# A change to a kernel

A Trainium2 kernel in raw Bass. Each change is traced through the code before it is run; then its result is given, and at the end why.

## The inputs

From the reference program:

~~~python
kernel_name = 'mk_cond_resid_d4_seqx_r4_0424c8'
~~~

The reference program's inputs, by name, type and shape:

~~~text
x: float32 [8, 512, 256]
itok_B_0_2: int32 [8]
itok_B_0_30: int32 [8]
itok_B_0_7: int32 [8]
condB_zX: float32 [8]
condB_zY: float32 [8]
condB_zR: float32 [8]
L0_cond_W1: float32 [256, 64]
L0_cond_b1: float32 [64]
L0_cond_v: float32 [64]
L1_cond_W: float32 [32, 256, 256]
L1_cond_b: float32 [32, 256]
L2_cond_wi: float32 [1024, 256]
L2_cond_wo: float32 [256, 1024]
L2_cond_common_wi_a: float32 [16, 256]
L2_cond_common_wi_b: float32 [1024, 16]
L2_cond_common_wo_a: float32 [16, 1024]
L2_cond_common_wo_b: float32 [256, 16]
L2_cond_experts_wi_a: float32 [8, 16, 256]
L2_cond_experts_wi_b: float32 [8, 1024, 16]
L2_cond_experts_wo_a: float32 [8, 16, 1024]
L2_cond_experts_wo_b: float32 [8, 256, 16]
~~~

## The kernel

This version passes the check below. Parts that the changes do not touch are left out, as marked.

~~~python
from contextlib import ExitStack
import concourse.bass as bass
from concourse import mybir
F32 = mybir.dt.float32
F32R = mybir.dt.float32r
BF16 = mybir.dt.bfloat16
I32 = mybir.dt.int32
ALU = mybir.AluOpType
ACT = mybir.ActivationFunctionType
ds = bass.ds
P = 128
B, S, D = 8, 512, 256
A = 64
F = 1024
C = D // P
J = S // P
KF = F // P
LORA_ALPHA = 2.0
RC = 16
ND = D + 2
NCAT, NEXP = 31, 8
XR = 4
Q = 32
NEG = -1e30
CF_ID, CF_TOK = 0, P
CF_LO, CF_SIGN = CF_TOK + J, CF_TOK + J + 2 + 1
CF_CLO, CF_CSIGN, CF_PICK = CF_SIGN + 3, CF_SIGN + 3 + B, CF_SIGN + 3 + 2 * B
CF_N = CF_PICK + J
CB_ID, CB_LO, CB_UP = 0, P, 2 * P
CB_MASK = 3 * P
CB_HOT = CB_MASK + 3 * J
CB_CSEL = CB_HOT + B
CB_N = CB_CSEL + P
GROUPS = [range(0, 2), range(2, B)]
EX = P + 1
WS = 4
EARLY = 6
ALPHA_N = D + F
BETA_N = F + D
# ... lines 40 to 43 left out
def build(nc, xT_d, xn_d, cf_d, cb_d, typeq_d, types_d, ids_d, z_d, w1_d, b1v_d, wc_d, bc_d, wi_d, wo_d,
          la_common_d, la_expert_d, lb_common_d, lb_expert_d, out_d):
    with ExitStack() as ctx:
        def sb(name, shape, dt=F32):
            return ctx.enter_context(nc.sbuf_tensor(name, shape, dt))
        def bank(name):
            return ctx.enter_context(nc.psum_tensor(name, [P, S], F32))
        def sem(name):
            return ctx.enter_context(nc.semaphore(name))
        cf = sb("cf", [P, CF_N])
        cb = sb("cb", [P, CB_N], BF16)
        typeq_i = sb("typeq_i", [P, 1], I32)
        types_i = sb("types_i", [P, B], I32)
# ... lines 57 to 66 left out
        cnt = sb("cnt", [P, B, J])
        z = sb("z", [P, 3, B])
        zc = sb("zc", [P, 3, B])
        w1 = sb("w1", [P, C, A])
        b1v = sb("b1v", [A, 2])
        sel = sb("sel", [P, B, P], BF16)
        diagmask = sb("diagmask", [P, B, P], BF16)
        diagterm = sb("diagterm", [P, 2, B, P], BF16)
        m3 = [sb(f"m3{g}", [P, S + J], BF16) for g in range(2)]
        scol = [sb(f"scol{g}", [P, J, 3 * Q]) for g in range(2)]
        e_in = sb("e_in", [P, 2, B, J])
        e_all = sb("e_all", [P, 2, B, J])
        lowest = sb("lowest", [P, 1])
        blockmax = sb("blockmax", [P, 2, J])
        maxcol = sb("maxcol", [P, 2, 1])
        maxtmp = sb("maxtmp", [P, J])
        coef = [sb(f"coef{g}", [P, S], F32R) for g in range(2)]
        e4_hi = sb("e4_hi", [P, J * EX], F32R)
        e4_lo = sb("e4_lo", [P, J * EX], F32R)
        cs = sb("cs", [P, ND], F32R)
        scratch = sb("scratch", [P, 4 * C * S])
        tanhT = sb("tanhT", [A, 2, S])
        xn = sb("xn", [P, 2, J, D])
        h_hi = sb("h_hi", [P, J, ND], F32R)
        h_lo = sb("h_lo", [P, J, ND], F32R)
# ... lines 92 to 118 left out
        x3 = sb("x3", [P, C, S])
        x3_next = sb("x3_next", [P, C, S])
        xT = scratch[:, :].rearrange("p (r c s) -> p r c s", r=XR, c=C)
        t_lin, t_quad, t_y, t_out = (xT[:, i] for i in range(4))
        rowbuf = [x2[:, :, :, :].rearrange("p a c s -> p (a c) s"), scratch[:, 0:4 * S].rearrange("p (a s) -> p a s", a=4)]
        negmax = sb("negmax", [3 * Q, S + J])
        rest = sb("rest", [3 * Q, S + J])
        mid = sb("mid", [3 * Q, S + J], BF16)
        xb = [bank("xb0"), bank("xb1")]
        tb_ = ctx.enter_context(nc.psum_tensor("tb", [P, C, S], F32))
        ob = ctx.enter_context(nc.psum_tensor("ob", [P, C, S], F32))
        rb = [bank("rb0"), bank("rb1")]
        names = """ld_cf ld_cb ld_small ld_w1 ld_wi ld_wo ld_common ld_xn ld_wc ld_lora ld_ids
        proj_mm score_mm turned tanh_done scol_done sel_done m3_done srow_used
        spread_mm e_in_done e_done coef_raw_done coef_hi_done coef_done
        carry_mm logit_mm num_mm turn_mm l1_mm fold_mm hid_mm out_mm
        h_hi_done exp_done c_hi_done x1_hi_done x2_done x2_hi_done hid_hi_done w_hi_done lin_done wc_hi_done
        h_lo_done e4_hi_done e4_lo_done c_done p_hi_done p_lo_done x1_done x1_lo_done x2_lo_done hid_lo_done w_sum_done
        x3_done quad_done out_done dve_step den_step prod_done
        zeros_done e4_zero ones_done lora_hi_done lora_done wc_res_done wc_lo_done w_lo_done srow_step y_done near_done shifted diag_step diag_done types_done stored""".split()
        s = {n: sem(n) for n in names}
        ld_xT = [sem(f"ld_xT{i}") for i in range(XR)]
        block = ctx.enter_context(nc.Block())
        FOLDS = [("wi", 0, 0), ("wi", 1, 0), ("wo", 0), ("wo", 1), ("wi", 0, 1), ("wi", 1, 1), ("wo", 2), ("wo", 3)]
        NFOLD = len(FOLDS)
        fold_at = {f: i for i, f in enumerate(FOLDS)}
        LORA = [(slice(0, D), slice(0, F)), (slice(D, D + F), slice(F, F + D))]
        def group(n):
            return 0 if isinstance(n, int) and n in GROUPS[0] else 1
        def spread(e4):
            return e4[:, :].rearrange("p (j x) -> p j x", x=EX)[:, :, 0:P:J]
        def wfold(f, part):
# ... lines 151 to 153 left out
        def near_features(eng, b):
            eng.wait_ge(s["shifted"], 4 * 16 * (b + 1))
            for c in range(C):
                eng.tensor_tensor(x3_next[:, c, :], x3_next[:, c, :], x3[:, 1 - c, :], ALU.add).then_inc(s["near_done"], 1)
        def product(eng, b):
            eng.wait_ge(s["lin_done"], b + 1)
            eng.tensor_tensor(t_lin, t_lin, x3[:, :, :], ALU.mult).then_inc(s["prod_done"], 1)
        @block.sync
        def _(sp):
            def load_xT(b):
                if b >= XR:
                    sp.wait_ge(s["proj_mm"], b - XR + 1)
                sp.dma_start(xT[:, b % XR], xT_d[b]).then_inc(ld_xT[b % XR], 16)
            def load_xn(n, slot):
                if not (isinstance(n, int) and n < 2):
                    sp.wait_ge(s["h_hi_done"], n)
                    sp.wait_ge(s["x1_done"], J * (n - 1))
                sp.dma_start(xn[:, ds(slot, 1)], xn_d[ds(n, 1)].rearrange("b p j d -> p b j d")).then_inc(s["ld_xn"], 16)
            def load_wc(n, slot):
                cat = sp.value_load(ids[0:1, ds(n, 1)], min_val=0, max_val=NCAT)
                need(sp, s["x2_done"], C * (n - 1))
                need(sp, s["wc_lo_done"], n)
                sp.dma_start(wc_raw[:, :, :], wc_d[ds(cat, 1)].rearrange("e p c d -> (e p) c d")).then_inc(s["ld_wc"], 16)
                sp.dma_start(bc[:, ds(slot, 1)], bc_d[ds(cat, 1)].rearrange("e p c -> p e c")).then_inc(s["ld_wc"], 16)
            def load_lora(n):
                expert = sp.value_load(ids[0:1, ds(n + B, 1)], min_val=0, max_val=NEXP - 1)
                need(sp, s["lora_done"], 4 * n)
                for raw, expert_d in ((la_raw, la_expert_d), (lb_raw, lb_expert_d)):
                    sp.dma_start(raw[4 * RC:, :], expert_d[ds(expert, 1)].rearrange("e r n -> (e r) n")).then_inc(s["ld_lora"], 16)
            load_xT(0)
            sp.dma_start(w1[:, :, :], w1_d).then_inc(s["ld_w1"], 16)
            sp.dma_start(b1v[:, :], b1v_d).then_inc(s["ld_w1"], 16)
            sp.dma_start(types_i[:, :], types_d).then_inc(s["ld_small"], 16)
            sp.dma_start(typeq_i[:, :], typeq_d).then_inc(s["ld_small"], 16)
            sp.dma_start(cb[:, :], cb_d).then_inc(s["ld_cb"], 16)
            load_xT(1)
            sp.dma_start(cf[:, :], cf_d).then_inc(s["ld_cf"], 16)
            sp.dma_start(z[:, :, :], z_d).then_inc(s["ld_small"], 16)
            sp.dma_start(ids[:, :], ids_d).then_inc(s["ld_ids"], 16)
            load_xT(2)
            load_xT(3)
            load_xn(0, 0)
            load_xT(4)
            for raw, common_d in ((la_raw, la_common_d), (lb_raw, lb_common_d)):
                sp.dma_start(raw[0:4 * RC, :], common_d).then_inc(s["ld_common"], 16)
            sp.wait_ge(s["ld_ids"], 16)
            load_lora(0)
            load_xT(5)
            sp.dma_start(wi[:, :, :], wi_d).then_inc(s["ld_wi"], 16)
            sp.dma_start(wo[:, :, :], wo_d).then_inc(s["ld_wo"], 16)
            load_wc(0, 0)
            load_xT(6)
            load_xT(7)
            sp.wait_ge(s["ld_xn"], 16)
            load_xn(1, 1)
            def shift(b):
                sp.wait_ge(s["x3_done"], b + 1)
                for half, to, at in ((0, slice(1, P), slice(0, P - 1)), (0, slice(0, 1), slice(0, 1)),
                                     (1, slice(0, P - 1), slice(1, P)), (1, slice(P - 1, P), slice(P - 1, P))):
                    sp.dma_start(x3_next[to, half, :], x3[at, 1 - half, :]).then_inc(s["shifted"], 16)
            def store(n):
                sp.wait_ge(s["out_done"], n + 1)
                sp.dma_start(out_d[ds(n, 1)].rearrange("b p c s -> (b p) c s"), t_out).then_inc(s["stored"], 16)
            def step(b, l3=True, xn_left=True):
                slot = b & 1
                load_lora(b + 1)
                if l3:
                    shift(b - 1)
                load_wc(b + 1, 1 - slot)
                if xn_left:
                    load_xn(b + 2, slot)
                if l3:
                    store(b - 1)
# ... lines 227 to 233 left out
            store(B - 1)
            sp.wait_ge(s["stored"], 16 * B)
        @block.tensor
        def _(pe):
            def split_matmul(out, w_hi, w_lo, x_hi, x_lo, first, last):
                pe.matmul(out, w_hi, x_hi, start=first, stop=False)
                pe.matmul(out, w_hi, x_lo, start=False, stop=False)
                return pe.matmul(out, w_lo, x_hi, start=False, stop=last)
            def project(b):
                pe.wait_ge(ld_xT[b % XR], 16 * (b // XR + 1))
                if b >= 2:
                    pe.wait_ge(s["scol_done"], b - 1)
                for c in range(C):
                    mm = pe.matmul(rb[b % 2][0:A, :], w1[:, c, :], xT[:, b % XR, c, :], start=c == 0, stop=c == C - 1)
                mm.then_inc(s["proj_mm"], 1)
            def score(b):
                pe.wait_ge(s["tanh_done"], b + 1)
                for j in range(J):
                    mm = pe.matmul(rb[b % 2][:, j:j + 1], tanhT[:, b % 2, j * P:(j + 1) * P], b1v[:, 1:2],
                                   start=True, stop=True)
                mm.then_inc(s["score_mm"], 1)
            def score_rows(g):
                pe.wait_ge(s["scol_done"], GROUPS[g].stop)
                if g:
                    pe.wait_ge(s["w_sum_done"], EARLY)
                for j in range(J):
                    mm = pe.transpose(tb_[0:3 * Q, 0, j * P:(j + 1) * P], scol[g][:, j, :], cf[:, CF_ID:CF_ID + P])
                mm.then_inc(s["turned"], 1)
            def spread_maxima(g):
                pe.wait_ge(s["m3_done"], g + 1)
                if g:
                    pe.wait_ge(s["x2_done"], C * 2)
                else:
                    pe.wait_ge(s["sel_done"], 1)
                blocks = m3[g][:, S:S + J]
                for b in GROUPS[g]:
                    pe.matmul(xb[1][:, b * J:(b + 1) * J], sel[:, b, :], blocks, start=True, stop=True)
                pe.matmul(xb[1][:, B * J:(B + 1) * J], cb[:, CB_CSEL:CB_CSEL + P], blocks, start=True, stop=True)
                pe.matmul(xb[0][:, :], cb[:, CB_CSEL:CB_CSEL + P], m3[g][:, 0:S], start=True, stop=True)\
                    .then_inc(s["spread_mm"], 1)
            def carry_sums(n):
                need(pe, s["x2_done"], C * n)
                if isinstance(n, int) and n == 0:
                    pe.wait_ge(s["ones_done"], 2)
                if isinstance(n, int) and n in (0, 2):
                    pe.wait_ge(s["coef_raw_done"], group(n) + 1)
                pe.wait_ge(s["e4_lo_done"], n + 1)
                pe.wait_ge(s["h_hi_done"], n + 1)
                pe.wait_ge(s["h_lo_done"], n + 1)
                for j in range(J):
                    cols = slice(j * P, (j + 1) * P)
                    mm = split_matmul(xb[0][:, 0:ND], e4_hi[:, cols], e4_lo[:, cols], h_hi[:, j, :], h_lo[:, j, :],
                                      j == 0, j == J - 1)
                mm.then_inc(s["carry_mm"], 1)
            def logits(n):
                need(pe, s["x2_done"], C * n)
                if isinstance(n, int) and n in (0, 2):
                    pe.wait_ge(s["e_in_done"], group(n) + 1)
                if isinstance(n, int) and n == 0:
                    pe.wait_ge(s["diag_done"], 1)
                pe.matmul(xb[1][:, :], sel[:, ds(n, 1), :].rearrange("p o m -> p (o m)"), m3[group(n)][:, 0:S],
                          start=True, stop=False)
                pe.matmul(xb[1][:, :], cb[:, CB_ID:CB_ID + P], diagmask[:, ds(n, 1), :].broadcast_to([P, J, P]),
                          start=False, stop=True).then_inc(s["logit_mm"], 1)
            def pool_block(n, j):
                if j == 0:
# ... lines 300 to 311 left out
            def turn(n, j):
                pe.wait_ge(s["x1_done"], J * n + j + 1)
                if j == 0:
                    pe.wait_ge(s["w_sum_done"], 2 if isinstance(n, int) and n == 0 else NFOLD * n + NFOLD // 2)
                for c in range(C):
                    mm = pe.transpose(tb_[:, c, j * P:(j + 1) * P], x1n[:, j, c * P:(c + 1) * P], cf[:, CF_ID:CF_ID + P])
                mm.then_inc(s["turn_mm"], 1)
            def layer1(n):
                pe.wait_ge(s["x1_hi_done"], n + 1)
                pe.wait_ge(s["x1_lo_done"], n + 1)
                pe.wait_ge(s["wc_hi_done"], n + 1)
                pe.wait_ge(s["wc_lo_done"], n + 1)
                for co in range(C):
                    for c in range(C):
                        cols = slice(co * P, (co + 1) * P)
                        mm = split_matmul(xb[co][:, :], wc_hi[:, c, cols], wc_lo[:, c, cols], x1_hi[:, c, :], x1_lo[:, c, :],
                                          c == 0, c == C - 1)
                    mm.then_inc(s["l1_mm"], 1)
            def fold(n, f):
                i = fold_at[f]
                if i in (0, 2):
                    pe.wait_ge(s["lora_done"], 4 * n + i + 2)
                first = isinstance(n, int) and n == 0
                if i in ((2, 3) if first else (NFOLD // 2, NFOLD // 2 + 1)):
                    pe.wait_ge(s["x1_lo_done"], n + 1)
                elif first and i < 2:
                    pe.wait_ge(s["srow_used"], 1)
                else:
                    pe.wait_ge(s["w_sum_done"], NFOLD * n + i - 1)
                    if first and i == EARLY:
                        pe.wait_ge(s["srow_used"], 2)
                if f[0] == "wi":
                    mm = pe.matmul(tb_[:, i % 2, :], la[:, f[1] * P:(f[1] + 1) * P], lb[:, f[2] * S:(f[2] + 1) * S],
                                   start=True, stop=True)
                else:
                    for k in range(2):
                        kf = 2 * f[1] + k
                        mm = pe.matmul(tb_[:, i % 2, k * D:(k + 1) * D], la[:, D + kf * P:D + (kf + 1) * P], lb[:, F:F + D],
                                       start=True, stop=True)
                mm.then_inc(s["fold_mm"], 1)
            def hidden(b, k):
                if isinstance(b, int) and b == 0 and k < 2:
                    pe.wait_ge(s["scol_done"], B - 1 + k)
                if k == 0:
                    pe.wait_ge(s["x2_hi_done"], C * (b + 1))
                    pe.wait_ge(s["x2_lo_done"], C * (b + 1))
                if k % (KF // 2) == 0:
                    ready = NFOLD * b + fold_at[("wi", 1, k // (KF // 2))] + 1
                    pe.wait_ge(s["w_hi_done"], ready)
                    pe.wait_ge(s["w_lo_done"], ready)
                need(pe, s["hid_lo_done"], KF * b + k - 1)
                for c in range(C):
                    cols = slice(k * P, (k + 1) * P)
                    mm = split_matmul(rb[k % 2][:, :], wi_hi[:, c, cols], wi_lo[:, c, cols], x2_hi[:, c, :], x2_lo[:, c, :],
                                      c == 0, c == C - 1)
                mm.then_inc(s["hid_mm"], 1)
            def output(b, k):
                if k == 0:
                    need(pe, s["x3_done"], b)
                if k % 2 == 0:
                    ready = NFOLD * b + fold_at[("wo", k // 2)] + 1
                    pe.wait_ge(s["w_hi_done"], ready)
                    pe.wait_ge(s["w_lo_done"], ready)
                pe.wait_ge(s["hid_hi_done"], KF * b + k + 1)
                pe.wait_ge(s["hid_lo_done"], KF * b + k + 1)
                for c in range(C):
                    cols = slice(c * P, (c + 1) * P)
                    mm = split_matmul(ob[:, c, :], wo_hi[:, k, cols], wo_lo[:, k, cols], hid_hi[:, k % 2, :],
                                      hid_lo[:, k % 2, :], k == 0, k == KF - 1)
                mm.then_inc(s["out_mm"], 1)
            def keep_warm(count):
                for _ in range(count):
                    pe.matmul(ob[:, 0, :], e4_lo[:, 0:P], e4_lo[:, 0:S], start=True, stop=True)
            pe.wait_ge(s["e4_zero"], 2)
            keep_warm(7)
            pe.wait_ge(s["ld_w1"], 32)
            project(0)
            project(1)
            score(0)
            score(1)
            pe.wait_ge(s["ld_cf"], 16)
            score_rows(0)
            project(2)
            project(3)
            score(2)
            score(3)
            spread_maxima(0)
            project(4)
            carry_sums(0)
            logits(0)
            score(4)
            fold(0, FOLDS[0])
            fold(0, FOLDS[1])
            project(5)
            for j in range(J):
                pool_block(0, j)
            score(5)
            for j in range(J):
                turn(0, j)
            project(6)
            layer1(0)
            fold(0, FOLDS[2])
            fold(0, FOLDS[3])
            score(6)
            project(7)
            def step(b):
                n = b + 1
                hidden(b, 0)
                if isinstance(b, int) and b == 0:
                    fold(0, FOLDS[4])
                    fold(0, FOLDS[5])
                    score(7)
                    score_rows(1)
                hidden(b, 1)
                fold(b, FOLDS[6])
                fold(b, FOLDS[7])
                carry_sums(n)
                logits(n)
                output(b, 0)
                hidden(b, 2)
                output(b, 1)
                hidden(b, 3)
                output(b, 2)
                fold(n, FOLDS[0])
                fold(n, FOLDS[1])
                hidden(b, 4)
                pool_block(n, 0)
                pool_block(n, 1)
                output(b, 3)
                fold(n, FOLDS[2])
                fold(n, FOLDS[3])
                pool_block(n, 2)
                hidden(b, 5)
                pool_block(n, 3)
                output(b, 4)
                for j in range(J):
                    turn(n, j)
                hidden(b, 6)
                output(b, 5)
                hidden(b, 7)
                layer1(n)
                fold(n, FOLDS[4])
                fold(n, FOLDS[5])
                output(b, 6)
                output(b, 7)
                if isinstance(b, int) and b == 0:
                    spread_maxima(1)
# ... lines 459 to 472 left out
        def _(act):
            def split_h(n):
                act.wait_ge(s["ld_xn"], 16 * (n + 1))
                need(act, s["num_mm"], J * n)
                act.activation(h_hi[:, :, 0:D], xn[:, ds(n & 1, 1)].rearrange("p o j d -> p (o j) d"),
                               ACT.Copy).then_inc(s["h_hi_done"], 1)
            def exps(n):
                act.wait_ge(s["logit_mm"], n + 1)
                need(act, s["p_lo_done"], n)
                for l in range(J):
                    act.activation(p_raw[:, 0, l * P:(l + 1) * P], xb[1][:, l * P:(l + 1) * P], ACT.Exp,
                                   bias=scol[group(n)][:, l, ds(n, 1)]).then_inc(s["exp_done"], 1)
            def round_carry(n):
                act.wait_ge(s["carry_mm"], n + 1)
                need(act, s["num_mm"], J * n)
                act.activation(cs[:, :], xb[0][:, 0:ND], ACT.Copy,
                               scale=cf[:, ds(n + CF_CSIGN, 1)]).then_inc(s["c_hi_done"], 1)
            def spread_exps(g):
                act.wait_ge(s["e_in_done"], g + 1)
# ... lines 492 to 495 left out
                act.activation(coef[g][:, :], p_raw[:, 1, :], ACT.Copy,
                               scale=cf[:, CF_SIGN + 2:CF_SIGN + 3]).then_inc(s["coef_hi_done"], 1)
            def split_x1(n):
                act.wait_ge(s["turn_mm"], J * (n + 1))
                need(act, s["l1_mm"], C * n)
                act.activation(x1_hi[:, :, :], tb_[:, :, :], ACT.Copy).then_inc(s["x1_hi_done"], 1)
            def bias_x2(n):
                need(act, s["x3_done"], n - 1)
                for c in range(C):
                    act.wait_ge(s["l1_mm"], C * n + c + 1)
                    act.activation(x2[:, ds(n & 1, 1), c, :].rearrange("p o s -> p (o s)"), xb[c][:, :], ACT.Identity,
                                   bias=bc[:, ds(n & 1, 1), c]).then_inc(s["x2_done"], 1)
            def split_wc(n):
                act.wait_ge(s["wc_res_done"], 2 * (n + 1))
                need(act, s["l1_mm"], C * n)
                act.activation(wc_hi[:, :, :], wc_raw[:, :, :], ACT.Copy).then_inc(s["wc_hi_done"], 1)
            def round_lora(n, g):
                if g == 0:
                    act.wait_ge(s["ld_lora"], 2 * 16 * (n + 1))
                need(act, s["fold_mm"], NFOLD * n - 2 + 2 * g)
                for i, cols in enumerate(LORA[g]):
                    part, raw = ((la, la_raw), (lb, lb_raw))[i]
                    act.activation(part[:, cols], raw[:, cols], ACT.Copy,
                                   scale=cf[:, CF_SIGN + i:CF_SIGN + i + 1]).then_inc(s["lora_hi_done"], 1)
            def relu_hidden(b, k):
                act.wait_ge(s["hid_mm"], KF * b + k + 1)
                need(act, s["out_mm"], KF * b + k - 1)
                act.activation(hid_hi[:, k % 2, :], rb[k % 2][:, :], ACT.Relu).then_inc(s["hid_hi_done"], 1)
            def split_w(n, i):
                act.wait_ge(s["w_sum_done"], NFOLD * n + i + 1)
                used = KF * n - (KF // 2 if i < NFOLD // 2 else 0)
                need(act, s["hid_mm"] if FOLDS[i][0] == "wi" else s["out_mm"], used)
                act.activation(wfold(FOLDS[i], "hi"), w_sum[:, i % WS, :], ACT.Copy).then_inc(s["w_hi_done"], 1)
            def linear(b):
                act.wait_ge(s["x3_done"], b + 1)
                need(act, s["quad_done"], b)
                if isinstance(b, int) and b == 0:
                    act.wait_ge(s["m3_done"], 2)
                act.activation(t_lin, x3[:, :, :], ACT.Identity, bias=zc[:, 1, ds(b, 1)],
                               scale=zc[:, 2, ds(b, 1)]).then_inc(s["lin_done"], 1)
            def tanh(b):
                act.wait_ge(s["proj_mm"], b + 1)
                if b >= 2:
                    act.wait_ge(s["score_mm"], b - 1)
                act.activation(tanhT[:, b % 2, :], rb[b % 2][0:A, :], ACT.Tanh, bias=b1v[:, 0:1]).then_inc(s["tanh_done"], 1)
            act.wait_ge(s["ld_w1"], 32)
            tanh(0)
            tanh(1)
            split_h(0)
            act.wait_ge(s["ld_cf"], 16)
            tanh(2)
            tanh(3)
            act.wait_ge(s["ld_common"], 2 * 16)
            round_lora(0, 0)
            round_lora(0, 1)
            spread_exps(0)
            tanh(4)
            round_carry(0)
            exps(0)
            tanh(5)
            split_w(0, 0)
            split_w(0, 1)
            split_wc(0)
            split_x1(0)
            tanh(6)
            bias_x2(0)
            split_w(0, 2)
            split_w(0, 3)
            tanh(7)
            split_w(0, 4)
            split_w(0, 5)
            split_h(1)
            def step(b, last=False, h_left=True):
                n = b + 1
                first = isinstance(b, int) and b == 0
                relu_hidden(b, 0)
                relu_hidden(b, 1)
                if not first:
                    linear(b - 1)
                split_w(b, 6)
                split_w(b, 7)
                if last:
                    for k in range(2, KF):
                        relu_hidden(b, k)
                    return
                round_carry(n)
                exps(n)
                relu_hidden(b, 2)
                round_lora(n, 0)
                relu_hidden(b, 3)
                round_lora(n, 1)
                relu_hidden(b, 4)
                split_w(n, 0)
                split_w(n, 1)
                split_wc(n)
                relu_hidden(b, 5)
                split_w(n, 2)
                split_w(n, 3)
                split_x1(n)
                relu_hidden(b, 6)
                if h_left:
                    split_h(n + 1)
                relu_hidden(b, 7)
                bias_x2(n)
                split_w(n, 4)
                split_w(n, 5)
                if first:
                    spread_exps(1)
# ... lines 604 to 611 left out
        def _(v):
            steps = [0]
            def link(ins):
                ins.then_inc(s["dve_step"], 1)
                steps[0] += 1
                v.wait_ge(s["dve_step"], steps[0])
            def scores_in(b):
                g = group(b)
                v.wait_ge(s["score_mm"], b + 1)
                src = rb[b % 2][:, 0:J].rearrange("p (j o) -> p j o", o=1).broadcast_to([P, J, 3])
                v.tensor_copy(scol[g][:, :, b:b + 2 * Q + 1:Q], src).then_inc(s["scol_done"], 1)
            def types_masks():
                v.wait_ge(s["ld_small"], 48)
                link(v.tensor_copy(types[:, :], types_i[:, :]))
                for col in range(2):
                    link(v.tensor_scalar(batc[:, col], types[:, :], float(col), None, ALU.is_equal))
                link(v.tensor_tensor(batc[:, 3], batc[:, 0], batc[:, 1], ALU.add))
                link(v.tensor_scalar(batc[:, 2], batc[:, 3], -1.0, 1.0, ALU.mult, ALU.add))
                v.tensor_scalar(batneg[:, :, :], batc[:, 0:3], NEG, None, ALU.mult).then_inc(s["types_done"], 1)
                link(v.tensor_copy(typeq[:, :], typeq_i[:, :]))
                for col in range(2):
                    link(v.tensor_scalar(rowc[:, col:col + 1], typeq[:, :], float(col), None, ALU.is_equal))
                link(v.tensor_tensor(rowc[:, 3:4], rowc[:, 0:1], rowc[:, 1:2], ALU.add))
                link(v.tensor_scalar(rowc[:, 2:3], rowc[:, 3:4], -1.0, 1.0, ALU.mult, ALU.add))
                link(v.tensor_scalar(rowneg[:, :], rowc[:, 0:3], NEG, None, ALU.mult))
                link(v.tensor_scalar(rowc[:, 0:3], rowc[:, 0:3], -1.0, None, ALU.mult))
                v.wait_ge(s["ld_cb"], 16)
                link(v.tensor_scalar(blockneg[:, :], cb[:, CB_MASK:CB_MASK + J], rowneg[:, 0:1], None, ALU.mult))
                for t in (1, 2):
                    link(v.scalar_tensor_tensor(out=blockneg[:, :], in0=cb[:, CB_MASK + t * J:CB_MASK + (t + 1) * J],
                                                scalar=rowneg[:, t:t + 1], in1=blockneg[:, :], op0=ALU.mult, op1=ALU.add))
                q3 = slice(3 * Q, 4 * Q)
                for g in range(2):
                    link(v.tensor_copy(m3[g][q3, 0:S].rearrange("p (j t) -> p j t", j=J),
                                       blockneg[q3, :].rearrange("p (j o) -> p j o", o=1).broadcast_to([Q, J, P])))
                    link(v.memset(m3[g][q3, S:S + J], 0.0))
            def counts():
                v.wait_ge(s["ld_cf"], 16)
                link(v.tensor_tensor(cnt_a[:, :], batc[:, 0], batc[:, 1], ALU.subtract))
                link(v.tensor_scalar(cnt_b[:, :], batc[:, 1], float(S + 1), None, ALU.mult))
                link(v.scalar_tensor_tensor(out=cnt_b[:, :], in0=batc[:, 2], scalar=float(S - 1), in1=cnt_b[:, :],
                                            op0=ALU.mult, op1=ALU.add))
                for j in range(J):
                    link(v.scalar_tensor_tensor(out=cnt[:, :, j], in0=cnt_a[:, :], scalar=cf[:, CF_TOK + j:CF_TOK + j + 1],
                                                in1=cnt_b[:, :], op0=ALU.mult, op1=ALU.add))
            def reaction():
                link(v.tensor_tensor(zc[:, 0], z[:, 0], z[:, 1], ALU.add))
                link(v.tensor_scalar(zc[:, 1], zc[:, 0], -2.0, 1.0, ALU.mult, ALU.add))
                link(v.tensor_tensor(zc[:, 1], zc[:, 1], z[:, 2], ALU.add))
                link(v.tensor_scalar(zc[:, 2], z[:, 2], -1.0, None, ALU.mult))
            rows = slice(0, 3 * Q)
            def row_maxima(g):
                premax, postmax = (rowbuf[g][rows, i, :] for i in range(2))
                srow = tb_[rows, 0, :]
                floor = lowest[rows, :].broadcast_to([3 * Q, S])
                v.wait_ge(s["turned"], g + 1)
                v.tensor_tensor_scan(premax, srow, floor, -3e38, ALU.max, ALU.max).then_inc(s["srow_step"], 1)
                v.tensor_tensor_scan(postmax[:, ::-1], srow[:, ::-1], floor, -3e38, ALU.max, ALU.max)\
                    .then_inc(s["srow_step"], 1)
                v.tensor_reduce(blockmax[rows, g, :], srow.rearrange("p (j t) -> p j t", j=J), mybir.AxisListType.X,
                                ALU.max).then_inc(s["srow_used"], 1)
                v.wait_ge(s["srow_step"], 2 * (g + 1))
                v.wait_ge(s["srow_used"], g + 1)
                link(v.tensor_scalar(negmax[:, S:S + J], blockmax[rows, g, :], -1.0, None, ALU.mult))
            def pick_maxima(g):
                premax, postmax, exmax = (rowbuf[g][rows, i, :] for i in range(3))
                link(v.tensor_tensor(exmax[:, 1:S - 1], premax[:, 0:S - 2], postmax[:, 2:S], ALU.max))
                link(v.tensor_copy(exmax[:, 0:1], postmax[:, 1:2]))
                link(v.tensor_copy(exmax[:, S - 1:S], premax[:, S - 2:S - 1]))
                out = negmax[:, 0:S]
                link(v.tensor_scalar(out, premax, rowc[rows, 0:1], None, ALU.mult))
                link(v.scalar_tensor_tensor(out=out, in0=postmax, scalar=rowc[rows, 1:2], in1=out, op0=ALU.mult, op1=ALU.add))
                link(v.scalar_tensor_tensor(out=out, in0=exmax, scalar=rowc[rows, 2:3], in1=out, op0=ALU.mult, op1=ALU.add))
# ... lines 685 to 702 left out
            def spread_e(n):
                if isinstance(n, int) and n in (0, 2):
                    v.wait_ge(s["e_done"], group(n) + 1)
                    v.wait_ge(s["e4_zero"], 2)
                need(v, s["carry_mm"], n)
                e = e_all[:, group(n), ds(n, 1), :].rearrange("p o j -> p (o j)").rearrange("p (j o) -> p j o", o=1)\
                    .broadcast_to([P, J, Q])
                v.tensor_scalar(spread(e4_hi), e, 1.0, None, ALU.mult).then_inc(s["e4_hi_done"], 1)
                v.wait_ge(s["e4_hi_done"], n + 1)
                v.tensor_tensor(spread(e4_lo), e, spread(e4_hi).bitcast(F32), ALU.subtract).then_inc(s["e4_lo_done"], 1)
            def split_carry(n):
                v.wait_ge(s["c_hi_done"], n + 1)
                v.scalar_tensor_tensor(out=cs[:, :], in0=xb[0][:, 0:ND], scalar=cf[:, ds(n + CF_CLO, 1)],
                                       in1=cs[:, :].bitcast(F32), op0=ALU.mult, op1=ALU.add).then_inc(s["c_done"], 1)
            def split_p(n):
                v.wait_ge(s["exp_done"], J * (n + 1))
                need(v, s["num_mm"], J * n)
                v.tensor_copy(p_hi[:, :], p_raw[:, 0, :]).then_inc(s["p_hi_done"], 1)
                v.wait_ge(s["p_hi_done"], n + 1)
                v.tensor_tensor(p_lo[:, :], p_raw[:, 0, :], p_hi[:, :].bitcast(F32), ALU.subtract).then_inc(s["p_lo_done"], 1)
# ... lines 723 to 732 left out
            def split_lora(n, g):
                for i, cols in enumerate(LORA[g]):
                    part, raw = ((la, la_raw), (lb, lb_raw))[i]
                    v.wait_ge(s["lora_hi_done"], 4 * n + 2 * g + i + 1)
                    v.scalar_tensor_tensor(out=part[:, cols], in0=raw[:, cols], scalar=cf[:, CF_LO + i:CF_LO + i + 1],
                                           in1=part[:, cols].bitcast(F32), op0=ALU.mult, op1=ALU.add).then_inc(s["lora_done"], 1)
            def split_x1(n):
                v.wait_ge(s["x1_hi_done"], n + 1)
                need(v, s["l1_mm"], C * n)
                v.tensor_tensor(x1_lo[:, :, :], tb_[:, :, :], x1_hi[:, :, :].bitcast(F32), ALU.subtract).then_inc(s["x1_lo_done"], 1)
            def split_x2(n):
                need(v, s["hid_mm"], KF * n)
                for c in range(C):
# ... lines 746 to 749 left out
                    v.tensor_tensor(x2_lo[:, c, :], x2_c, x2_hi[:, c, :].bitcast(F32), ALU.subtract).then_inc(s["x2_lo_done"], 1)
            def add_w(n, i):
                v.wait_ge(s["fold_mm"], NFOLD * n + i + 1)
                need(v, s["w_hi_done"], NFOLD * n + i - WS + 1)
                need(v, s["w_lo_done"], NFOLD * n + i - WS + 1)
                v.scalar_tensor_tensor(out=w_sum[:, i % WS, :], in0=tb_[:, i % 2, :], scalar=LORA_ALPHA,
                                       in1=wfold(FOLDS[i], "raw"), op0=ALU.mult, op1=ALU.add).then_inc(s["w_sum_done"], 1)
            def split_hidden(b, k):
                v.wait_ge(s["hid_hi_done"], KF * b + k + 1)
                need(v, s["out_mm"], KF * b + k - 1)
                v.scalar_tensor_tensor(out=hid_lo[:, k % 2, :], in0=rb[k % 2][:, :], scalar=0.0, in1=hid_hi[:, k % 2, :].bitcast(F32),
                                       op0=ALU.max, op1=ALU.subtract).then_inc(s["hid_lo_done"], 1)
            def finish_x3(b):
# ... lines 763 to 767 left out
                need(v, s["quad_done"], b)
                v.tensor_tensor(x3[:, :, :], ob[:, :, :], x2[:, ds(b & 1, 1)].rearrange("p o c s -> p (o c) s"),
                                ALU.add).then_inc(s["x3_done"], 1)
            def quadratic(b):
                v.wait_ge(s["prod_done"], b + 1)
                v.wait_ge(s["near_done"], C * (b + 1))
                need(v, s["out_done"], b)
                v.scalar_tensor_tensor(out=t_quad, in0=x3_next[:, :, :], scalar=z[:, 0, ds(b, 1)], in1=t_lin, op0=ALU.mult,
                                       op1=ALU.add).then_inc(s["quad_done"], 1)
            def finish_out(b):
                v.wait_ge(s["y_done"], 3 * (b + 1))
                v.wait_ge(s["quad_done"], b + 1)
                need(v, s["stored"], 16 * b)
                v.scalar_tensor_tensor(out=t_out, in0=t_y, scalar=z[:, 1, ds(b, 1)], in1=t_quad, op0=ALU.mult,
                                       op1=ALU.add).then_inc(s["out_done"], 1)
            v.memset(scol[0][:, :, :], 0.0).then_inc(s["zeros_done"], 1)
            v.memset(scol[1][:, :, :], 0.0).then_inc(s["zeros_done"], 1)
            v.memset(lowest[:, :], -3e38).then_inc(s["zeros_done"], 1)
            types_masks()
            v.wait_ge(s["zeros_done"], 3)
            scores_in(0)
            counts()
            scores_in(1)
            row_maxima(0)
            pick_maxima(0)
            part_maxima(0)
            scores_in(2)
            scores_in(3)
            spread_in(0)
            spread_e(0)
            split_lora(0, 0)
            split_coef(0)
            split_carry(0)
            scores_in(4)
            split_p(0)
            v.wait_ge(s["ld_wi"], 16)
            add_w(0, 0)
            finish_x1(0, 0)
            finish_x1(0, 1)
            add_w(0, 1)
            finish_x1(0, 2)
            finish_x1(0, 3)
            scores_in(5)
            split_lora(0, 1)
            split_x1(0)
            reaction()
            spread_e(1)
            split_x2(0)
            scores_in(6)
            v.wait_ge(s["ld_wo"], 16)
            add_w(0, 2)
            add_w(0, 3)
            add_w(0, 4)
            add_w(0, 5)
            scores_in(7)
            def step(b, last=False, e_left=True):
                n = b + 1
                first = isinstance(b, int) and b == 0
                split_hidden(b, 0)
                if first:
                    row_maxima(1)
                split_hidden(b, 1)
                add_w(b, 6)
                add_w(b, 7)
                if last:
                    for k in range(2, KF):
                        split_hidden(b, k)
                        if k == KF - 2:
                            quadratic(b - 1)
                            finish_out(b - 1)
                    finish_x3(b)
                    return
                split_carry(n)
                split_p(n)
                split_hidden(b, 2)
                split_lora(n, 0)
                split_hidden(b, 3)
                split_lora(n, 1)
                add_w(n, 0)
                add_w(n, 1)
                finish_x1(n, 0)
                split_hidden(b, 4)
                finish_x1(n, 1)
                add_w(n, 2)
                add_w(n, 3)
                finish_x1(n, 2)
                finish_x1(n, 3)
                split_hidden(b, 5)
                if first:
                    pick_maxima(1)
                else:
                    quadratic(b - 1)
                split_x1(n)
                split_hidden(b, 6)
                split_hidden(b, 7)
                if first:
                    part_maxima(1)
                else:
                    finish_out(b - 1)
                split_x2(n)
                add_w(n, 4)
                add_w(n, 5)
                if e_left and not first:
                    spread_e(n + 1)
                finish_x3(b)
                if first:
                    spread_in(1)
                    spread_e(n + 1)
                    split_coef(1)
# ... lines 877 to 887 left out
        def _(pool):
            def add_residual(n):
                pool.wait_ge(s["ld_wc"], 32 * (n + 1))
                for c in range(C):
                    diag = wc_raw[:, c, c * P:(c + 1) * P]
                    pool.tensor_tensor(diag, diag, cf[:, CF_ID:CF_ID + P], ALU.add).then_inc(s["wc_res_done"], 1)
            def split_wc(n):
                pool.wait_ge(s["wc_hi_done"], n + 1)
                need(pool, s["l1_mm"], C * n)
                pool.tensor_tensor(wc_lo[:, :, :], wc_raw[:, :, :], wc_hi[:, :, :].bitcast(F32), ALU.subtract).then_inc(s["wc_lo_done"], 1)
            def split_w(n, i):
                pool.wait_ge(s["w_hi_done"], NFOLD * n + i + 1)
                pool.tensor_tensor(wfold(FOLDS[i], "lo"), w_sum[:, i % WS, :], wfold(FOLDS[i], "hi").bitcast(F32),
                                   ALU.subtract).then_inc(s["w_lo_done"], 1)
            def along_tokens(b):
                pool.wait_ge(s["x3_done"], b + 1)
                need(pool, s["out_done"], b)
                ends = ((0, 1), (S - 1, S - 2))
                for t, at in ends:
                    pool.tensor_tensor(t_y[:, :, t:t + 1], x3[:, :, at:at + 1], x3[:, :, at:at + 1],
                                       ALU.add).then_inc(s["y_done"], 1)
                pool.tensor_tensor(t_y[:, :, 1:S - 1], x3[:, :, 0:S - 2], x3[:, :, 2:S], ALU.add).then_inc(s["y_done"], 1)
            def split_h(n):
                pool.wait_ge(s["h_hi_done"], n + 1)
                need(pool, s["num_mm"], J * n)
                pool.tensor_tensor(h_lo[:, :, 0:D], xn[:, ds(n & 1, 1)].rearrange("p o j d -> p (o j) d"),
                                   h_hi[:, :, 0:D].bitcast(F32), ALU.subtract).then_inc(s["h_lo_done"], 1)
            def diagonal_masks():
                pool.wait_ge(s["types_done"], 1)
                terms = (diagmask[:, :, :], diagterm[:, 0], diagterm[:, 1])
                for t, col in enumerate((CB_LO, CB_UP, CB_ID)):
                    pool.tensor_tensor(terms[t], cb[:, col:col + P].rearrange("p (o m) -> p o m", o=1).broadcast_to([P, B, P]),
                                       batneg[:, t].rearrange("p (b o) -> p b o", o=1).broadcast_to([P, B, P]),
                                       ALU.mult).then_inc(s["diag_step"], 1)
                pool.wait_ge(s["diag_step"], 3)
                pool.tensor_tensor(diagmask[:, :, :], diagmask[:, :, :], terms[1], ALU.add).then_inc(s["diag_step"], 1)
                pool.wait_ge(s["diag_step"], 4)
                pool.tensor_tensor(diagmask[:, :, :], diagmask[:, :, :], terms[2], ALU.add).then_inc(s["diag_done"], 1)
            pool.memset(h_lo[:, :, D:ND].bitcast(F32), 0.0).then_inc(s["ones_done"], 1)
            pool.memset(h_hi[:, :, D:ND].bitcast(F32), 1.0).then_inc(s["ones_done"], 1)
            pool.memset(e4_hi[:, :].bitcast(F32), 0.0).then_inc(s["e4_zero"], 1)
            pool.memset(e4_lo[:, :].bitcast(F32), 0.0).then_inc(s["e4_zero"], 1)
            pool.wait_ge(s["ld_cb"], 16)
            pool.tensor_copy(sel[:, :, :], cb[:, CB_HOT:CB_HOT + B].rearrange("p (k o) -> p k o", o=1)
                             .broadcast_to([P, B, P])).then_inc(s["sel_done"], 1)
            diagonal_masks()
            split_h(0)
            split_w(0, 0)
            split_w(0, 1)
            pool.wait_ge(s["ld_cf"], 16)
            add_residual(0)
            split_wc(0)
            for i in range(2, EARLY):
                split_w(0, i)
            split_h(1)
            def step(b, last=False, h_left=True):
                n = b + 1
                for i in range(EARLY, NFOLD):
                    split_w(b, i)
                if not (isinstance(b, int) and b == 0):
                    product(pool, b - 1)
                    along_tokens(b - 1)
                if not last:
                    add_residual(n)
                if not (isinstance(b, int) and b == 0):
                    near_features(pool, b - 1)
                if last:
                    return
                split_w(n, 0)
                split_w(n, 1)
                split_wc(n)
                split_w(n, 2)
                split_w(n, 3)
                if h_left:
                    split_h(n + 1)
                for i in range(NFOLD // 2, EARLY):
                    split_w(n, i)
# ... lines 965 to 971 left out
def kernel(**inputs):
# ... lines 973 to 983 left out
    cf = np.zeros((P, CF_N), np.float32)
# ... lines 985 to 1036 left out
    for name in ("la_common", "lb_common"):
        arrays[name] = np.tile(arrays[name], (4, 1))
    for name in ("la_expert", "lb_expert"):
        arrays[name] = np.tile(arrays[name], (1, 4, 1))
    nc = bacc.Bacc("TRN2", target_bir_lowering=False, num_devices=1)
    feed, args = {}, []
    for name, array in arrays.items():
        array = np.ascontiguousarray(array)
        feed[f"{name}_dram"] = array
        args.append(nc.dram_tensor(f"{name}_dram", array.shape, mybir.dt.from_np(array.dtype), kind="ExternalInput").ap())
    out = nc.dram_tensor("out_dram", (B, P, C, S), F32, kind="ExternalOutput").ap()
# ... lines 1048 to 1051 left out
~~~

## The check

Each version is built for the chip and then run in the instruction-level simulator with its race detector on. The run must end, and the outputs must be finite and agree with the reference within bounds. A version can fail by a data race, a semaphore race, a deadlock, NaN or inf, wrong values, a read of memory that it has not written, or a refusal by the build. The simulator fills memory that was never written with NaN and refuses most reads of bytes that still belong to an earlier tile.

## Change 1, to the kernel above

~~~diff
--- before.py
+++ after.py
@@ -128,7 +128,7 @@
         tb_ = ctx.enter_context(nc.psum_tensor("tb", [P, C, S], F32))
         ob = ctx.enter_context(nc.psum_tensor("ob", [P, C, S], F32))
         rb = [bank("rb0"), bank("rb1")]
-        names = """ld_cf ld_cb ld_small ld_w1 ld_wi ld_wo ld_common ld_xn ld_wc ld_lora ld_ids
+        names = """ld_cf ld_cb ld_types ld_z ld_w1 ld_wi ld_wo ld_common ld_xn ld_wc ld_lora ld_ids
         proj_mm score_mm turned tanh_done scol_done sel_done m3_done srow_used
         spread_mm e_in_done e_done coef_raw_done coef_hi_done coef_done
         carry_mm logit_mm num_mm turn_mm l1_mm fold_mm hid_mm out_mm
@@ -183,12 +183,12 @@
             load_xT(0)
             sp.dma_start(w1[:, :, :], w1_d).then_inc(s["ld_w1"], 16)
             sp.dma_start(b1v[:, :], b1v_d).then_inc(s["ld_w1"], 16)
-            sp.dma_start(types_i[:, :], types_d).then_inc(s["ld_small"], 16)
-            sp.dma_start(typeq_i[:, :], typeq_d).then_inc(s["ld_small"], 16)
+            sp.dma_start(types_i[:, :], types_d).then_inc(s["ld_types"], 16)
+            sp.dma_start(typeq_i[:, :], typeq_d).then_inc(s["ld_types"], 16)
             sp.dma_start(cb[:, :], cb_d).then_inc(s["ld_cb"], 16)
+            sp.dma_start(cf[:, :], cf_d).then_inc(s["ld_cf"], 16)
             load_xT(1)
-            sp.dma_start(cf[:, :], cf_d).then_inc(s["ld_cf"], 16)
-            sp.dma_start(z[:, :, :], z_d).then_inc(s["ld_small"], 16)
+            sp.dma_start(z[:, :, :], z_d).then_inc(s["ld_z"], 16)
             sp.dma_start(ids[:, :], ids_d).then_inc(s["ld_ids"], 16)
             load_xT(2)
             load_xT(3)
@@ -395,6 +395,7 @@
             project(3)
             score(2)
             score(3)
+            keep_warm(6)
             spread_maxima(0)
             project(4)
             carry_sums(0)
@@ -409,6 +410,7 @@
             for j in range(J):
                 turn(0, j)
             project(6)
+            keep_warm(6)
             layer1(0)
             fold(0, FOLDS[2])
             fold(0, FOLDS[3])
@@ -417,18 +419,24 @@
             def step(b):
                 n = b + 1
                 hidden(b, 0)
-                if isinstance(b, int) and b == 0:
+                first = isinstance(b, int) and b == 0
+                if first:
                     fold(0, FOLDS[4])
                     fold(0, FOLDS[5])
                     score(7)
+                hidden(b, 1)
+                if first:
                     score_rows(1)
-                hidden(b, 1)
-                fold(b, FOLDS[6])
-                fold(b, FOLDS[7])
+                else:
+                    fold(b, FOLDS[6])
+                    fold(b, FOLDS[7])
                 carry_sums(n)
                 logits(n)
                 output(b, 0)
                 hidden(b, 2)
+                if first:
+                    fold(b, FOLDS[6])
+                    fold(b, FOLDS[7])
                 output(b, 1)
                 hidden(b, 3)
                 output(b, 2)
@@ -558,22 +566,23 @@
             split_wc(0)
             split_x1(0)
             tanh(6)
+            split_h(1)
             bias_x2(0)
+            tanh(7)
             split_w(0, 2)
             split_w(0, 3)
-            tanh(7)
-            split_w(0, 4)
-            split_w(0, 5)
-            split_h(1)
             def step(b, last=False, h_left=True):
                 n = b + 1
                 first = isinstance(b, int) and b == 0
                 relu_hidden(b, 0)
+                if first:
+                    split_w(b, 4)
+                    split_w(b, 5)
                 relu_hidden(b, 1)
                 if not first:
                     linear(b - 1)
-                split_w(b, 6)
-                split_w(b, 7)
+                    split_w(b, 6)
+                    split_w(b, 7)
                 if last:
                     for k in range(2, KF):
                         relu_hidden(b, k)
@@ -581,6 +590,9 @@
                 round_carry(n)
                 exps(n)
                 relu_hidden(b, 2)
+                if first:
+                    split_w(b, 6)
+                    split_w(b, 7)
                 round_lora(n, 0)
                 relu_hidden(b, 3)
                 round_lora(n, 1)
@@ -621,7 +633,7 @@
                 src = rb[b % 2][:, 0:J].rearrange("p (j o) -> p j o", o=1).broadcast_to([P, J, 3])
                 v.tensor_copy(scol[g][:, :, b:b + 2 * Q + 1:Q], src).then_inc(s["scol_done"], 1)
             def types_masks():
-                v.wait_ge(s["ld_small"], 48)
+                v.wait_ge(s["ld_types"], 32)
                 link(v.tensor_copy(types[:, :], types_i[:, :]))
                 for col in range(2):
                     link(v.tensor_scalar(batc[:, col], types[:, :], float(col), None, ALU.is_equal))
@@ -655,6 +667,7 @@
                     link(v.scalar_tensor_tensor(out=cnt[:, :, j], in0=cnt_a[:, :], scalar=cf[:, CF_TOK + j:CF_TOK + j + 1],
                                                 in1=cnt_b[:, :], op0=ALU.mult, op1=ALU.add))
             def reaction():
+                v.wait_ge(s["ld_z"], 16)
                 link(v.tensor_tensor(zc[:, 0], z[:, 0], z[:, 1], ALU.add))
                 link(v.tensor_scalar(zc[:, 1], zc[:, 0], -2.0, 1.0, ALU.mult, ALU.add))
                 link(v.tensor_tensor(zc[:, 1], zc[:, 1], z[:, 2], ALU.add))
@@ -784,9 +797,9 @@
             v.memset(scol[1][:, :, :], 0.0).then_inc(s["zeros_done"], 1)
             v.memset(lowest[:, :], -3e38).then_inc(s["zeros_done"], 1)
             types_masks()
+            counts()
             v.wait_ge(s["zeros_done"], 3)
             scores_in(0)
-            counts()
             scores_in(1)
             row_maxima(0)
             pick_maxima(0)
@@ -817,18 +830,20 @@
             v.wait_ge(s["ld_wo"], 16)
             add_w(0, 2)
             add_w(0, 3)
-            add_w(0, 4)
-            add_w(0, 5)
-            scores_in(7)
             def step(b, last=False, e_left=True):
                 n = b + 1
                 first = isinstance(b, int) and b == 0
                 split_hidden(b, 0)
                 if first:
+                    add_w(b, 4)
+                    add_w(b, 5)
+                    scores_in(7)
+                split_hidden(b, 1)
+                if first:
                     row_maxima(1)
-                split_hidden(b, 1)
-                add_w(b, 6)
-                add_w(b, 7)
+                else:
+                    add_w(b, 6)
+                    add_w(b, 7)
                 if last:
                     for k in range(2, KF):
                         split_hidden(b, k)
@@ -840,6 +855,9 @@
                 split_carry(n)
                 split_p(n)
                 split_hidden(b, 2)
+                if first:
+                    add_w(b, 6)
+                    add_w(b, 7)
                 split_lora(n, 0)
                 split_hidden(b, 3)
                 split_lora(n, 1)
@@ -937,9 +955,9 @@
             pool.wait_ge(s["ld_cf"], 16)
             add_residual(0)
             split_wc(0)
+            split_h(1)
             for i in range(2, EARLY):
                 split_w(0, i)
-            split_h(1)
             def step(b, last=False, h_left=True):
                 n = b + 1
                 for i in range(EARLY, NFOLD):
~~~

### Trace

1. The hunks in order.
 - Names: `ld_small` becomes `ld_types` and `ld_z`.
 - SP loads: types and typeq increment `ld_types`, `z` increments `ld_z`, and the `cf` load moves ahead of `load_xT(1)`.
 - PE prologue: `keep_warm(6)` is added before `spread_maxima(0)`, and another before `layer1(0)`. Each reads `e4_lo` and writes `ob[:, 0, :]`.
 - PE step, b = 0: `score_rows(1)` goes after `hidden(b, 1)`, and folds 6 and 7 go after `hidden(b, 2)`; banks `tb_`, `rb`.
 - ACT prologue: `split_h(1)` and `tanh(7)` move earlier, and `split_w(0, 4)` and `(0, 5)` move into the step.
 - ACT step, b = 0: w 6 and 7 come after `relu_hidden(b, 2)`.
 - DVE: `types_masks` waits `ld_types` 32, `reaction` waits `ld_z` 16, and `counts()` comes before `scores_in(0)`.
 - DVE prologue and step: `add_w` 4 and 5 and `scores_in(7)` move into the step, `row_maxima(1)` goes after `split_hidden(b, 1)`, and `add_w` 6 and 7 go after `split_hidden(b, 2)`.
 - Pool: `split_h(1)` goes before the loop over `split_w(0, i)`.

2. Load semaphores. Two DMAs of 16 go onto `ld_types`, so `v.wait_ge(s["ld_types"], 32)` needs both in full. One DMA goes onto `ld_z`, and `reaction` waits for 16. The former wait of 48 also covered `z` for later readers; `quadratic` and `finish_out` run on DVE after `reaction`, and ACT `linear` uses `zc` (made by DVE from `z`). `counts` waits `ld_cf` and uses `batc`, whose links are complete. These changes close.

3. First added `keep_warm(6)`. Each trip is `pe.matmul(ob[:, 0, :], e4_lo[:, 0:P], e4_lo[:, 0:S], start=True, stop=True)`. The zeros of `e4_lo` are covered by the earlier `pe.wait_ge(s["e4_zero"], 2)`. Can `spread_e(0)` overwrite `e4_lo` during it? That write waits `e_done` >= 1. `spread_exps(0)` begins with a wait on `e_in_done`, which `spread_in(0)` produces; `spread_in` is not printed, so its wait on `spread_mm` cannot be quoted. If it consumes the result of `spread_maxima(0)` in `xb`, `spread_mm` comes after these matmuls on PE. The Trainium skill's page on TensorE says MATMULs start and complete in program order, so that increment would cover the reads. The bank `ob` has no reader yet, and `output(0, 0)` starts anew with k == 0. Nothing printed speaks against this place.

4. Second added `keep_warm(6)`. PE order is now `turn(0, 0..3)`, `project(6)`, `keep_warm(6)`, `layer1(0)`. `project(6)` waits `ld_xT[2]` >= 32 and `scol_done` >= 5. The six matmuls carry no wait of their own and no increment. They read `e4_lo` columns 0 to 511.
 Who writes `e4_lo` next? DVE does, in `spread_e(1)`: `v.tensor_tensor(spread(e4_lo), e, spread(e4_hi).bitcast(F32), ALU.subtract)`. `spread` takes columns j*129 + 0, 4, ..., 124 on all partitions: 0 to 124, 129 to 253, 258 to 382, 387 to 511. All of these lie inside the range read.

5. Is that write held until the added matmuls finish? The waits in `spread_e(1)` are as follows. The branch for n in (0, 2) is skipped. `need(v, s["carry_mm"], n)` is for n = 1, and `carry_sums(0)` raises `carry_mm` to 1 long before. Then comes `v.wait_ge(s["e4_hi_done"], 2)`, raised by DVE itself.
 Before it on DVE stand `split_lora(0, 1)`, `split_x1(0)` and `reaction()`. `split_x1(0)` waits `x1_hi_done` >= 1, which ACT gives after `act.wait_ge(s["turn_mm"], J * (n + 1))`, that is `turn_mm` >= 4. `turn_mm` reaches 4 at `turn(0, 3)`, before `project(6)` and the added block. The `need` on `l1_mm` there has target 0. `reaction` waits `ld_z` and its own links.
 `scores_in(5)` waits `score_mm` >= 6, from `score(5)`, also before `turn`. `finish_x1` is partly left out, but its four calls for n = 0 come before `split_x1(0)` and feed `x1_done`, on which `turn(0, j)` waits; a wait there on something after `turn` would stop the kernel.

6. Could the opposite order hold, with PE waiting for `e4_lo_done` >= 2 first? The only wait on it is in `carry_sums(1)`, `pe.wait_ge(s["e4_lo_done"], n + 1)`, in the step after the block. The first PE increment behind the block is `l1_mm` from `layer1(0)`, and DVE needs that only through `split_x2(0)`, which stands after `spread_e(1)`. `project(6)` waiting `scol_done` >= 5 covers only `scores_in(4)`.
 So PE reads of `e4_lo` and the DVE write have no ordering path either way. After `turn(0, 3)`, PE runs two project matmuls and six warm matmuls, while ACT and DVE go through `split_x1` to `spread_e(1)`; overlap is possible, and a detector that follows orderings reports it either way. The values would not matter, since `ob` is overwritten, so the fault is the race itself.

7. Remaining prologue. ACT `split_h(1)` waits `ld_xn` 32 and `num_mm` >= 4, which `pool_block(0, 3)` is presumed to give. SP needs `proj_mm` >= 4 for `load_xT(7)` before `load_xn(1, 1)`; no cycle. `tanh(7)` waits `proj_mm` >= 8; `project(7)` follows folds 2 and 3 and `score(6)`, and `fold(0, FOLDS[3])` needs only `x1_lo_done`, so `split_w(0, 2)` is not needed first. Pool `split_h(1)` waits `h_hi_done` >= 2, free of `w_hi_done` 3.

8. Step b = 0. `hidden(0, 0)` needs `scol_done` 7 and `w_hi_done`/`w_lo_done` 2. Folds 4 and 5 need `w_sum_done` 3 and 4, from `add_w(0, 2)` and `(0, 3)`. DVE runs `split_hidden(0, 0)`, `add_w` 4 and 5, then `scores_in(7)`, giving `scol_done` 8 for `hidden(0, 1)`. `score_rows(1)` has `w_sum_done` >= 6 before it writes `tb_` bank 0. `row_maxima(1)` gives `srow_used` 2, and fold 6 waits for it. Fold 7 waits `w_sum_done` 6, and `add_w` 6 and 7 follow `split_hidden(0, 2)`, whose `hidden(0, 2)` precedes the folds on PE. ACT runs w 4 and 5 between relus 0 and 1, and w 6 and 7 after relu 2; the order of `w_hi_done` stays 5, 6, 7, 8. No cycle appears in the printed lines.

9. Weighing. The reordered step closes on printed waits. The second `keep_warm(6)` reads `e4_lo` while `spread_e(1)` may write it, and every printed wait between them stops at `turn_mm` or earlier. This is met in the prologue, before the step begins. The forecast is a data race on `e4_lo` in SBUF between PE and DVE.

Verdict before the run: it fails with a data race (chance of passing: 4 in 100).

### Result

The version failed with a data race.

~~~text
RaceCondition: Single-core race (core 0)
WRITE(e4_lo) without proper synchronization with prior op READ(e4_lo) which is PE instruction #105, but this WRITE is only synchronized with PE instructions through #97.
Prior Instruction I-461 :  PE Matmult out=[dt.float32@ob_set:[[1024, 128], [1, 512]]] in=[dt.float32r@e4_lo_set:[[516, 128], [1, 512]], dt.float32r@e4_lo_set:[[516, 128], [1, 128]]] start_tensor_calc=True stop_tensor_calc=True tile_size=(128, 128) tile_position=(0, 0) 
Current Instruction I-2141 : DVE TensorTensor wait:S[e4_hi_done]>=2 out=[dt.float32r@e4_lo_set:[[516, 128], [129, 4], [4, 32]]] in=[dt.float32@e_all_set+4:[[64, 128], [1, 4], [0, 32]], dt.float32@e4_hi_set:[[516, 128], [129, 4], [4, 32]]] op=AluOpType.subtract  update:S[e4_lo_done]++1
~~~

## Trying a fix

Step 6 found this fault: PE #105 is the last matmul of the second `keep_warm(6)`, #97 the last transpose of `turn(0, 3)`, and I-2141 the `e4_lo` write in `spread_e(1)`. A DVE wait on `l1_mm` supplies the missing order and keeps the warm block in place.

~~~diff
--- before.py
+++ after.py
@@ -825,4 +825,5 @@
             split_x1(0)
             reaction()
+            v.wait_ge(s["l1_mm"], 1)
             spread_e(1)
             split_x2(0)
~~~

The first `l1_mm` increment follows the added matmuls on PE, so waiting for 1 covers their reads. `layer1(0)` needs `x1_lo_done`, given by DVE before the new wait, and ACT and Pool results that do not need `spread_e(1)`; no cycle appears. The second increment follows the counted one on PE. A fault in the reordered step, or in left-out lines, could still surface, but its printed waits close, so a pass is likely. Chance of passing: 88 in 100.

The patched version passed the check.

The pass confirms that waiting for `l1_mm` 1 orders the reads of the second `keep_warm(6)` before the write in `spread_e(1)`, and that neither this wait nor the reordered step leaves a fault the check sees; the patched version was not run on a chip. It cures the fault and keeps the whole change. It gives up the overlap of `spread_e(1)` with the first half of `layer1(0)`. By the code, placing the warm block before `turn(0, 0)` would also order it; that was not run.

## Why change 1 failed

The deciding rule comes from the message: a write needs an ordering path from an earlier read of the same bytes by another engine, whatever the values are.

In the passing kernel the only printed call of `keep_warm` ran at the start of the PE queue, ahead of the PE increments that later DVE work waits on.

On a chip the product would be discarded: `output(0, 0)` starts `ob` afresh, and the read does not alter what DVE writes. By the code only the checker objects (not run).

The trace in hindsight. The forecast was right. Steps 5 and 6 decided it, and both hold in that: every printed wait before `spread_e(1)` stops at `turn_mm` 4, and the first PE increment behind the warm matmuls is `l1_mm`.

One detail of step 5 is false: it calls `finish_x1` partly left out, but no line of its body is printed.

Step 3 rested on the unseen `spread_in`; the message names a write at `e4_hi_done` 2, so the first added block is not the reported pair. Step 5 leaned on `finish_x1`, and steps 6 and 7 on `split_x2` and `pool_block`, both partly left out. The pass of the patched version, which keeps the reordered step, settles step 8's doubt about a cycle for the simulator.

To carry over. When a filler matmul that was safe at the start of a kernel is called again later, check which engines have since begun to write the buffer it reads, and whether an increment on or after the filler reaches each write that is to follow it.
